# A change to a kernel

A Trainium2 kernel in raw Bass. Each change is traced through the code before it is run; then its result is given, and at the end why.

## The inputs

From the reference program:

~~~python
kernel_name = 'mk_early_fusion_d1_tok_img768_r4_66c0dc'
~~~

The reference program's inputs, by name, type and shape:

~~~text
x: float32 [16, 3, 128, 128]
txt: float32 [16, 32, 192]
L0_tok_conv_w: float32 [192, 3, 16, 16]
L0_tok_conv_b: float32 [192]
L0_tok_wq: float32 [192, 192]
L0_tok_bq: float32 [192]
L0_tok_wk: float32 [192, 192]
L0_tok_bk: float32 [192]
L0_tok_wv: float32 [192, 192]
L0_tok_bv: float32 [192]
L0_tok_wo: float32 [192, 192]
L0_tok_bo: float32 [192]
L0_attn_W_in: float32 [192, 768]
L0_attn_conv_w: float32 [4, 1, 384]
L0_attn_conv_b: float32 [384]
L0_attn_W_x: float32 [384, 80]
L0_attn_W_dt: float32 [48, 384]
L0_attn_b_dt: float32 [384]
L0_attn_A_log: float32 [384, 16]
L0_attn_D_param: float32 [384]
L0_attn_W_out: float32 [384, 192]
L0_ffn_w_in: float32 [1024, 192]
L0_ffn_g_in: float32 [192]
L0_ffn_w_out: float32 [192, 512]
L0_ffn_g_out: float32 [512]
~~~

## The kernel

This version passes the check below. Parts that the changes do not touch are left out, as marked.

~~~python
from contextlib import ExitStack
import math
import concourse.bass as bass
from concourse import mybir
F32 = mybir.dt.float32
BF16 = mybir.dt.bfloat16
ALU = mybir.AluOpType
ACT = mybir.ActivationFunctionType
AX = mybir.AxisListType
NB, NP, NT = 16, 64, 32
L = NP + NT
D = 192
F = 96
HEADS, HD = 12, 16
HPT = F // HD
KT = 6
PAIRS = NB // 2
GP = 512
DI, CT = 384, 3
NS = 16
RANK = 48
HB = NB // 2
HT = HB * L
FH = 512
KW = 4
MAGIC = 12582912.0
SMALL_T = 2.0 ** -8
LN_EPS, RMS_EPS, Q_EPS = 1e-5, 1e-6, 1e-5
HALF_LN_GUARD = 0.5 * 12.0 * math.log(10.0)
A_LOG_TOP = 80.0
QB = 4
QT = QB * L
NQ = NB // QB
PAIR = 2
BLOCK = NS // PAIR
QSTEPS = 3 * BLOCK
STEPS = NQ * QSTEPS
VRING, GRING = 6, 4
A_LOG_LOW = -80.0
EDGE_DECAY = 256.0
SCORES0_AT = 2
STEP = CT * QT
PW = PAIR * QT
VECTOR_C = (1, 4, 6)
MIXER = dict(stats=-34, root=-33, xn=-32, turn=-31, turned=-30, xi0=-30, xi1=-29, xi2=-29, tap0=-29, tap1=-28, tap2=-28,
             conv0=-28, conv1=-27, conv2=-26, z0=-15, z1=-14, z2=-13, tz0=-14, tz1=-13, tz2=-12, zs0=-13, zs1=-12, zs2=-11,
             tu=-25, us=-22, x=-22, x_out=-21, dt0=-21, dt1=-20, dt2=-19, dto0=-20, dto1=-19, dto2=-18, exps=-17, logs=-16,
             series_a=-15, series_b=-13, select=-14, larger=-11, total=-9, times_u=-8, later=-6, edges=-4)
FFN = dict(yg0=-15, yg1=-7, yg2=1, out0=2, out1=3, add0=3, add1=4, spread=5, root_in=6, center=6, gain_in=7, max_in=9,
           scale_in=10, quant_in=11, q1=12, q1_out=13, mean_square=23, scale_out=25, quant_out0=26, quant_out1=27,
           q2a=27, q2b=28, q2_out0=28, q2_out1=29, f2a=29, f2b=30, finish0=30, finish1=31)
for b in range(QB):
    FFN.update({"gate%d" % b: 13 + b, "tanh%d" % b: 14 + b, "silu%d" % b: 15 + b, "up%d" % b: 16 + b, "times%d" % b: 17 + b,
                "square%d" % b: 18 + b, "gain%d" % b: 19 + b, "max%d" % b: 21 + b})
AT = {(name, q): QSTEPS * q + r for q in range(1, NQ) for name, r in MIXER.items()}
AT.update({(name, q): QSTEPS * (q + 1) + r for q in range(NQ) for name, r in FFN.items()})
FIRST_MIXER = dict(stats=-6, root=-6, xn=-5, turn=-5, turned=-4, xi0=-3, xi1=-2, xi2=-2, tap0=0, tap1=0, tap2=1,
                   conv0=1, conv1=1, conv2=2, z0=12, z1=13, z2=14, tz0=13, tz1=14, tz2=15, zs0=14, zs1=15, zs2=16,
                   tu=3, us=5, x=5, x_out=6, dt0=6, dt1=7, dt2=8, dto0=7, dto1=8, dto2=9, exps=10, logs=11,
                   series_a=12, series_b=14, select=13, larger=15, total=18, times_u=19, later=21, edges=22)
AT.update({(name, 1): g for name, g in FIRST_MIXER.items()})
AT.update({("plus1", 0): 2, ("later1", 0): 2, ("times_u1", 0): 3, ("edges1", 0): 4,
           ("plus2", 0): 5, ("later2", 0): 7, ("times_u2", 0): 8, ("edges2", 0): 9})
FIRST_STEP, LAST_STEP = -6, STEPS + 32
def due(name, g):
    return [q for q in range(NQ) if AT.get((name, q)) == g]
SCALAR_WORK = dict(xn=4, turned=2, tap0=1, tap1=1, tap2=1, tz0=1, tz1=1, tz2=1, tu=2, x_out=1, dto0=2, dto1=2, dto2=2,
                   exps=2, logs=6, quant_in=4, q1_out=2, tanh0=1, tanh1=1, tanh2=1, tanh3=1, square0=1, square1=1,
                   square2=1, square3=1, quant_out0=2, quant_out1=2, q2_out0=2, q2_out1=2)
def scalar_work(g):
    return sum(n for name, n in SCALAR_WORK.items() for q in due(name, g))
PE_JOBS = (("turn", (("turn", 0), ("turn", 1))), ("xi0", (("xi", 0),)), ("xi1", (("xi", 1),)), ("xi2", (("xi", 2),)),
           ("z0", (("z", 0),)), ("z1", (("z", 1),)), ("z2", (("z", 2),)), ("x", (("x", 0),)),
           ("dt0", (("dt", 0),)), ("dt1", (("dt", 1),)), ("dt2", (("dt", 2),)), ("out0", (("out", 0),)), ("out1", (("out", 1),)),
           ("q1", (("q1", 0), ("q1", 1))),
           ("gate0", (("gate", 0),)), ("gate1", (("gate", 1),)), ("gate2", (("gate", 2),)), ("gate3", (("gate", 3),)),
           ("up0", (("up", 0),)), ("up1", (("up", 1),)), ("up2", (("up", 2),)), ("up3", (("up", 3),)),
           ("q2a", (("q2", 0), ("q2", 1))), ("q2b", (("q2", 2), ("q2", 3))), ("f2a", (("f2", 0),)), ("f2b", (("f2", 1),)))
LAST_READ = {"turn0": "turned", "turn1": "turned", "x0": "x_out", "q10": "q1_out", "q11": "q1_out",
             "q20": "q2_out0", "q21": "q2_out0", "q22": "q2_out1", "q23": "q2_out1", "f20": "finish0", "f21": "finish1"}
for i in range(QB):
    LAST_READ.update({"xi%d" % i: "conv%d" % i, "z%d" % i: "zs%d" % i, "dt%d" % i: "dto%d" % i, "out%d" % i: "add%d" % i,
                      "gate%d" % i: "silu%d" % i, "up%d" % i: "times%d" % i})
JOBS = [("turn", 0, 0), ("turn", 0, 1), ("xi", 0, 0), ("xi", 0, 1), ("xi", 0, 2), ("z", 0, 0), ("z", 0, 1), ("z", 0, 2),
        ("x", 0, 0), ("dt", 0, 0), ("dt", 0, 1), ("dt", 0, 2)]
FRONT_JOBS = len(JOBS)
for g in range(FIRST_STEP, LAST_STEP):
    for stage, jobs in PE_JOBS:
        for q in due(stage, g):
            JOBS += [(kind, q, i) for kind, i in jobs]
WIDE_FROM = JOBS.index(("out", NQ - 1, 0))
ORDINAL = {key: sum(k[0] == key[0] for k in JOBS[:i + 1]) for i, key in enumerate(JOBS)}
def banks_of_jobs():
    last, of, before = {}, {}, {}
    for i, key in enumerate(JOBS):
        open_ = range(6, 8) if i < FRONT_JOBS else range(5, 8) if i < WIDE_FROM else range(8)
        left = AT.get((LAST_READ["%s%d" % (key[0], key[2])], key[1]), FIRST_STEP - FRONT_JOBS + i)
        of[key] = min(open_, key=lambda k: last.get(k, (FIRST_STEP - 99, k)))
        before[key] = last[of[key]][2] if of[key] in last else None
        last[of[key]] = (left, i, key)
    return of, before
BANK_OF, BEFORE = banks_of_jobs()
def early_fusion(nc, x_cols, txt, cw, vec96, wq, wk, wv, wo, bo, vec128, w_in, w_xd, w_xbc, w_dt, w_out,
                 f_in, f_out, g_in, g_out, cst, out):
    bc_dram = nc.dram_tensor("bc_rows", (NQ, NS, 2, QT), F32).ap()
    with ExitStack() as ctx:
        def sb(name, shape, dt=F32):
            return ctx.enter_context(nc.sbuf_tensor(name, shape, dt))
        sems = {}
        def sem(name):
            if name not in sems:
                sems[name] = ctx.enter_context(nc.semaphore(name))
            return sems[name]
        CST = sb("cst_sb", [128, 262])
        ident, headmask = CST[:, 0:128], CST[0:F, 256:262]
        v128 = sb("v128", [128, 69])
        convw = v128[:, 0:12].rearrange("p (m k) -> p m k", k=KW)
        convb, bdt, dpar = v128[:, 12:15], v128[:, 15:18], v128[:, 18:21]
        alog = v128[:, 21:69]
        Aneg = sb("Aneg", [128, NS, CT])
        Ahalf = sb("Ahalf", [128, NS, CT])
        edge = sb("edge", [128, CT])
        guard = sb("guard", [128, 1])
        magic = sb("magic", [128, 2])
        minus_half = sb("minus_half", [128, QB])
        minus_one = sb("minus_one", [128, QB])
        eighth = sb("eighth", [128, 128])
        diagD = sb("diagD", [128, CT, 128])
        v96 = sb("v96", [F, 8])
        w_in_sb = sb("w_in_sb", [F, 2, 2 * DI])
        w_x_sb = sb("w_x_sb", [128, CT, F])
        w_dt_sb = sb("w_dt_sb", [RANK, DI])
        w_out_sb = sb("w_out_sb", [128, CT, D])
        f_in_q = sb("f_in_q", [F, 2, 2 * FH], BF16)
        f_out_q = sb("f_out_q", [128, 4, D], BF16)
        g_in_bc = sb("g_in_bc", [F, D])
        g_out_bc = sb("g_out_bc", [F, FH])
        bo_bc = sb("bo_bc", [NP, D])
        ones = sb("ones", [128, 128])
        wsum = sb("wsum", [128, 2])
        wmean = sb("wmean", [128, 2])
        wscale = sb("wscale", [128, 2])
        bst = sb("bst", [L, QB, 6])
        bmv = sb("bmv", [L, QB, 2])
        rstd = sb("rstd", [L, QB])
        nmr = sb("nmr", [L, QB])
        h = sb("h", [L, NB, D])
        bc = sb("bc", [128, BLOCK, PAIR, 2, QT])
        keep = sb("keep", [128, QT])
        SLOTS, RINGS = 0, 10 * STEP
        MIX = RINGS + (VRING + GRING) * PW
        REST = MIX + STEP + 2 * QB * D + QT
        BIG = REST + 7024
        big = sb("big", [128, BIG])
        used = [0]
        def carve(n, lanes=128, at=None):
            if at is not None:
                used[0] = at
            a = used[0]
            used[0] += n
            assert used[0] <= BIG, used[0]
            return big[0:lanes, a:a + n]
        def tile3(n=CT, at=None):
            return carve(n * QT, at=at).rearrange("p (m t) -> p m t", m=n)
        used[0] = SLOTS
        u, delta, later, du, sres = ([None, None] for _ in range(5))
# ... lines 167 to 170 left out
        pres = tile3(at=MIX)
        xn = carve(QB * D, L).rearrange("p (b c) -> p b c", b=QB)
# ... lines 173 to 202 left out
        y2T = carve(QB * 4 * L // 2).bitcast(BF16).rearrange("p (s g t) -> p s g t", s=QB, g=4)
        def part(slots, q, m=slice(0, CT)):
            return slots[q % 2][:, m]
        PS = ctx.enter_context(nc.psum_tensor("PS", [128, 8 * 512], F32))
        def bank(i, n=1):
            return PS[:, 512 * i:512 * (i + n)]
        y_sum = bank(0)[:, 0:QT]
        def states(g):
            return bank(1 + 2 * (g % 2), 2)[:, 0:PW]
        def state_of(g, e):
            return states(g)[:, QT * e:QT * (e + 1)]
        def place(g):
            return g // QSTEPS, g // BLOCK % CT, g % BLOCK
        def on_vector(g):
            return g % BLOCK in VECTOR_C
        def count(vector, g):
            return sum(on_vector(k) == vector for k in range(g + 1))
        def rows_of(g, s):
            return bc[:, g % BLOCK, :, s, :]
        def pair(ap):
            return ap.rearrange("p (e t) -> p e t", e=PAIR)
        values_out, turned_out = bank(4)[:, 0:HEADS * (HD + 1)], bank(4)[0:F, 256:512]
        project_out = bank(5)[0:NP, 0:2 * D]
        def job_bank(*key):
            return bank(BANK_OF[key])
        def job_here(engine, kind, q, i):
            engine.wait_ge(sem("job_" + kind), ORDINAL[kind, q, i])
        def job_left(engine, kind, q, i):
            engine.wait_ge(sem("left_" + kind), ORDINAL[kind, q, i])
        def released(engine, g):
            if on_vector(g):
                engine.wait_ge(sem("c_vector"), count(True, g))
            else:
                engine.wait_ge(sem("guarded"), count(False, g))
        def summed_ready(engine, g):
            if on_vector(g):
                engine.wait_ge(sem("c_vector"), count(True, g))
            else:
                engine.wait_ge(sem("c_pool"), count(False, g))
        def delta_of(q, m):
            return m + 1 if q == 0 else CT + q
        LOADS = {"x1": 1, "cw": 1, "v": 3, "qkv": 3, "wo": 2, "txt": 1, "ffn": 2, "mix": 5, "g": 2}
# ... lines 245 to 247 left out
            def load(name, dst, src):
                sp.dma_start(dst, src).then_inc(sem("ld_" + name), 16)
# ... lines 250 to 271 left out
            def store(q):
                sp.wait_ge(sem("left_f2"), ORDINAL["f2", q, 1])
                sp.dma_start(out[QB * q:QB * (q + 1)].rearrange("b l d -> l b d"),
                             h[:, QB * q:QB * (q + 1), :]).then_inc(sem("out_stored"), 16)
# ... lines 276 to 294 left out
        def _(pool):
            P = nc.gpsimd
            chain = [0]
            def link(ins):
                chain[0] += 1
                ins.then_inc(sem("pool_chain"), 1)
                pool.wait_ge(sem("pool_chain"), chain[0])
# ... lines 302 to 308 left out
            def block_keys(p):
                hf, c = p // 4, (p % 4) * 128
                pool.wait_ge(sem("qkv_sb"), 8 if hf == 0 else 12)
                if p >= 2:
                    pool.wait_ge(sem("s_ps"), p - 1)
                P.tensor_tensor(
                    kbd[:, p % 2],
                    kT[:, hf, :, c:c + 128].unsqueeze(2).broadcast_to([F, 2, HPT, 128]),
                    headmask.unsqueeze(1).unsqueeze(3).broadcast_to([F, 2, HPT, 128]),
                    ALU.mult).then_inc(sem("kbd_ready"), 1)
            def root(q):
                pool.wait_ge(sem("var_b"), q + 1)
                link(P.tensor_scalar(rstd[:, :], bmv[:, :, 1], 1.0, LN_EPS, ALU.mult, ALU.add))
                link(P.tensor_tensor(rstd[:, :], rstd[:, :], minus_half[0:L, :], ALU.pow))
                link(P.tensor_tensor(nmr[:, :], bmv[:, :, 0], rstd[:, :], ALU.mult))
                P.tensor_scalar(nmr[:, :], nmr[:, :], -1.0, 0.0, ALU.mult, ALU.add).then_inc(sem("norm_b"), 1)
            def series_a(q, m=slice(0, CT)):
                P.tensor_scalar(part(du, q, m), part(later, q, m), -0.5, 1.0, ALU.mult, ALU.add).then_inc(sem("half_series"), 1)
            def series_b(q, m=slice(0, CT)):
                P.tensor_tensor(part(du, q, m), part(du, q, m), part(later, q, m), ALU.mult).then_inc(sem("series_ready"), 1)
            def times_u(q, m=slice(0, CT)):
                pool.wait_ge(sem("delta_ready"), delta_of(q, m if q == 0 else 0))
                P.tensor_tensor(part(du, q, m), part(delta, q, m), part(u, q, m), ALU.mult).then_inc(sem("du_ready"), 1)
            def edges(q, m):
                pool.wait_ge(sem("later_ready"), CT * q + m + 1)
                pool.wait_ge(sem("du_ready"), delta_of(q, m))
                pool.wait_ge(sem("edge_ready"), 1)
                P.tensor_tensor(part(delta, q, m).rearrange("p (b l) -> p b l", b=QB)[:, :, 0], ones[:, 0:QB],
                                edge[:, m:m + 1].broadcast_to([128, QB]), ALU.mult).then_inc(sem("edges_in"), 1)
            def times_b(g):
                q, m, j = place(g)
                if m == 0:
                    pool.wait_ge(sem("bc_here%d" % j), 16 * (q + 1))
                if j == 0:
                    pool.wait_ge(sem("du_ready"), delta_of(q, m))
                if g >= VRING:
                    pool.wait_ge(sem("y_acc"), g - VRING + 1)
                P.tensor_tensor(pair(vR[:, g % VRING]), part(du, q, m).unsqueeze(1).broadcast_to([128, PAIR, QT]),
                                rows_of(g, 0), ALU.mult).then_inc(sem("v_ready"), 1)
            def times_c(g):
                pool.wait_ge(sem("guarded"), count(False, g))
                v = pair(vR[:, g % VRING])
                P.tensor_tensor(v, v, rows_of(g, 1), ALU.mult).then_inc(sem("c_pool"), 1)
            def root_in(q):
                S = st[:, q]
                pool.wait_ge(sem("var_ready"), q + 1)
                link(P.tensor_scalar(S[:, 2], dmv[:, q, :, 1], 1.0 + RMS_EPS, RMS_EPS * LN_EPS, ALU.mult, ALU.add))
                link(P.tensor_tensor(S[:, 2], S[:, 2], minus_half[0:L, :], ALU.pow))
            def center(q):
                if q:
                    job_here(pool, "q1", q - 1, 1)
                P.tensor_tensor(xq, h[:, QB * q:QB * (q + 1), :], dmv[:, q, :, 0:1].broadcast_to([L, QB, D]),
                                ALU.subtract).then_inc(sem("centered"), 1)
            def gain_in(q):
                pool.wait_ge(sem("ld_g"), 16 * LOADS["g"])
                pool.wait_ge(sem("centered"), q + 1)
                P.tensor_tensor(xq, xq, g_in_bc[:, :].unsqueeze(1).broadcast_to([L, QB, D]), ALU.mult
                                ).then_inc(sem("xg_ready"), 1)
            def scale_in(q):
                S = st[:, q]
                pool.wait_ge(sem("max_in"), q + 1)
                link(P.tensor_tensor(S[:, 4], S[:, 3], S[:, 2], ALU.mult))
                link(P.tensor_scalar(S[:, 4], S[:, 4], Q_EPS, 1.0, ALU.max, ALU.mult))
                link(P.tensor_tensor(S[:, 5], S[:, 4], minus_one[0:L, :], ALU.pow))
                link(P.tensor_tensor(S[:, 6], S[:, 5], S[:, 2], ALU.mult))
                P.tensor_scalar(S[:, 6], S[:, 6], 127.0, 0.0, ALU.mult, ALU.add).then_inc(sem("q1_scale"), 1)
                link(P.tensor_scalar(S[:, 8], S[:, 4], wmean[0:L, 0:1], 1.0 / 127.0, ALU.mult, ALU.mult))
                P.tensor_scalar(S[:, 18], S[:, 8], 0.5, 0.0, ALU.mult, ALU.add).then_inc(sem("half_scale"), 1)
                link(P.tensor_tensor(S[:, 17], S[:, 8], S[:, 8], ALU.mult))
                link(P.tensor_scalar(S[:, 17], S[:, 17], 0.5, 0.0, ALU.mult, ALU.add))
            def gain_out(q, b):
                pool.wait_ge(sem("sq_done"), QB * q + b + 1)
                P.tensor_tensor(yf[:, b], yf[:, b], g_out_bc[:, :], ALU.mult).then_inc(sem("yg_ready"), 1)
            def mean_square(q):
                S = st[:, q]
                pool.wait_ge(sem("sq_done"), QB * q + QB)
                link(P.tensor_tensor(S[:, 12], S[:, 17], S[:, 17], ALU.mult))
                link(P.tensor_tensor(S[:, 11], S[:, 12], S[:, 9], ALU.mult))
                link(P.tensor_scalar(S[:, 11], S[:, 11], 1.0 / FH, RMS_EPS, ALU.mult, ALU.add))
                link(P.tensor_tensor(S[:, 11], S[:, 11], minus_half[0:L, :], ALU.pow))
                link(P.tensor_tensor(S[:, 12], S[:, 11], S[:, 17], ALU.mult))
            def scale_out(q):
                S = st[:, q]
# ... lines 392 to 399 left out
            def beside(g):
                for q in due("root", g):
                    root(q)
                for q in due("series_a", g):
                    pool.wait_ge(sem("tt_ready"), delta_of(q, 0))
                    series_a(q)
                for q in due("series_b", g):
                    pool.wait_ge(sem("half_series"), delta_of(q, 0))
                    series_b(q)
                for q in due("times_u", g):
# ... lines 410 to 456 left out
        def _(pe):
            def mm(o_, l_, r_, start, stop):
                return pe.matmul(o_, l_, r_, start=start, stop=stop)
            pe.wait_ge(sem("ld_cw"), 16 * LOADS["cw"])
# ... lines 461 to 470 left out
            pe.wait_ge(sem("wsum_ready"), 1)
            mm(bank(7)[:, 0:2], ones[:, :], wsum[:, :], True, True).then_inc(sem("wsum_ps"), 1)
            pe.wait_ge(sem("ld_qkv"), 16 * LOADS["qkv"])
            at = 4
# ... lines 475 to 511 left out
            def turn_prob(p):
                pe.wait_ge(sem("p_ready"), p + 1)
                if p:
                    pe.wait_ge(sem("pT_sb"), p)
                for g in range(6):
                    ins = pe.transpose(bank(2, 2)[:, 128 * g:128 * g + 128], prob[:, p % 2, 128 * g:128 * g + 128],
                                       ident)
                ins.then_inc(sem("pT_ps"), 1)
# ... lines 520 to 532 left out
            def turn_out(p):
                pe.wait_ge(sem("ao_ready"), p + 1)
                if p:
                    pe.wait_ge(sem("aoT_sb"), p)
                for m in range(2):
                    ins = pe.transpose(turned_out[:, 128 * m:128 * m + 128], ao[:, p % 2, F * m:F * (m + 1)], ident)
                ins.then_inc(sem("aoT_ps"), 1)
# ... lines 540 to 550 left out
            issued = [0]
            def begin(*key):
                assert JOBS[issued[0]] == key, (JOBS[issued[0]], key)
                issued[0] += 1
                before = BEFORE[key]
                if before:
                    job_left(pe, *before)
                elif JOBS.index(key) >= WIDE_FROM:
                    pe.wait_ge(sem("yg_done"), CT * NQ)
                elif BANK_OF[key] == 5:
                    pe.wait_ge(sem("h_sb"), PAIRS)
                return job_bank(*key)
            def done(ins, kind):
                ins.then_inc(sem("job_" + kind), 1)
            def turn(q):
                pe.wait_ge(sem("xn_ready"), q + 1)
                for m in range(2):
                    o_ = begin("turn", q, m)
                    for b in range(QB):
                        ins = pe.transpose(o_[0:F, L * b:L * b + L], xn[:, b, F * m:F * (m + 1)], ident[0:L, 0:L])
                    done(ins, "turn")
            def in_proj(kind, q, j):
                if q == 0 and kind == "xi" and j == 0:
                    pe.wait_ge(sem("ld_mix"), 16 * LOADS["mix"])
                job_left(pe, "turn", q, 1)
                o_ = begin(kind, q, j)
                c = 128 * j + (DI if kind == "z" else 0)
                for m in range(2):
                    ins = mm(o_[:, 0:QT], w_in_sb[:, m, c:c + 128], xnT[:, m, :], m == 0, m == 1)
                done(ins, kind)
            def x_proj(q):
                pe.wait_ge(sem("u_ready"), q + 1)
                o_ = begin("x", q, 0)
                for m in range(CT):
                    ins = mm(o_[0:F, 0:QT], w_x_sb[:, m, :], part(u, q, m), m == 0, m == CT - 1)
                done(ins, "x")
            def dt_proj(q, m):
                job_left(pe, "x", q, 0)
                o_ = begin("dt", q, m)
                done(mm(o_[:, 0:QT], w_dt_sb[:, 128 * m:128 * m + 128], xd, True, True), "dt")
            def out_proj(q, j):
                pe.wait_ge(sem("yg_done"), CT * (q + 1))
                o_ = begin("out", q, j)
                for b2 in range(2):
                    t = L * (2 * j + b2)
                    for m in range(CT):
                        ins = mm(o_[0:L, D * b2:D * b2 + D], part(sres, q, m)[:, t:t + L], w_out_sb[:, m, :],
                                 m == 0, m == CT - 1)
                done(ins, "out")
            def turn_q1(q, j):
                pe.wait_ge(sem("q1_ready"), 2 * q + j + 1)
                o_ = begin("q1", q, j)[0:F, 0:4 * L].rearrange("p (b m t) -> p b m t", b=2, m=2)
                for b in range(2):
                    for m in range(2):
                        ins = pe.transpose(o_[:, b, m, :], xq[:, 2 * j + b, F * m:F * (m + 1)], ident[0:L, 0:L])
                done(ins, "q1")
            def ffn_in(kind, q, b):
                job_left(pe, "q1", q, b // 2)
                o_ = begin(kind, q, b)
                c = FH if kind == "gate" else 0
                for m in range(2):
                    ins = mm(o_[0:L, :], qTb[:, b, m, :], f_in_q[:, m, c:c + FH], m == 0, m == 1)
                done(ins, kind)
            def turn_q2(q, b):
                pe.wait_ge(sem("q2_ready"), QB * q + b + 1)
                o_ = begin("q2", q, b)
                for g in range(4):
                    ins = pe.transpose(o_[:, L * g:L * (g + 1)], yq[:, b, 128 * g:128 * g + 128], ident[0:L, 0:L])
                done(ins, "q2")
            def ffn_out(q, j):
                job_left(pe, "q2", q, 2 * j + 1)
                o_ = begin("f2", q, j)
                for b2 in range(2):
                    for g in range(4):
                        ins = mm(o_[0:L, D * b2:D * b2 + D], y2T[:, 2 * j + b2, g, :], f_out_q[:, g, :],
                                 g == 0, g == 3)
                done(ins, "f2")
            def sum_y(g):
                q, m, j = place(g)
                if j == 0:
                    if g:
                        pe.wait_ge(sem("yg_done"), g // BLOCK)
                    pe.matmul(y_sum, diagD[:, m, :], part(u, q, m), start=True, stop=False, skip_group_check=True)
                summed_ready(pe, g)
                for e in range(PAIR):
                    ins = pe.matmul(y_sum, eighth[:, :], vR[:, g % VRING, QT * e:QT * (e + 1)], start=False, stop=True,
                                    skip_group_check=True)
                ins.then_inc(sem("y_acc"), 1)
            def beside(g):
                for q in due("turn", g):
                    turn(q)
                for kind in ("xi", "z"):
                    for j in range(CT):
                        for q in due("%s%d" % (kind, j), g):
                            in_proj(kind, q, j)
                for q in due("x", g):
                    x_proj(q)
                for m in range(CT):
                    for q in due("dt%d" % m, g):
                        dt_proj(q, m)
                for j in range(2):
                    for q in due("out%d" % j, g):
                        out_proj(q, j)
                for q in due("q1", g):
                    turn_q1(q, 0)
                    turn_q1(q, 1)
                for kind in ("gate", "up"):
                    for b in range(QB):
                        for q in due("%s%d" % (kind, b), g):
                            ffn_in(kind, q, b)
                for q in due("q2a", g):
                    turn_q2(q, 0)
                    turn_q2(q, 1)
# ... lines 664 to 709 left out
        def _(act):
            A = nc.scalar
# ... lines 712 to 716 left out
            at = 0
            def evac(dst, bias):
                nonlocal at
                act.wait_ge(sem("qkv_ps"), at + 1)
                A.activation(dst, bank(at % 8)[0:F, :], ACT.Identity, bias=bias).then_inc(sem("qkv_sb"), 1)
                at += 1
            for hf in range(2):
# ... lines 724 to 731 left out
            for hf in range(2):
                for s in range(2):
                    act.wait_ge(sem("qkv_ps"), at + 1)
                    for par in range(2):
                        lanes = slice(64 * par, 64 * par + 64)
                        b0 = 8 * hf + 4 * s
                        ins = A.activation(
                            vbd[lanes, b0:b0 + 4, :, 17 * par:17 * par + HD],
                            bank(at % 8)[lanes, 0:4 * F].rearrange("p (b g c) -> p b g c", b=4, g=6), ACT.Copy)
                    ins.then_inc(sem("qkv_sb"), 1)
                    at += 1
            def normed(q):
                act.wait_ge(sem("norm_b"), q + 1)
                if q:
                    job_here(act, "turn", q - 1, 1)
                for b in range(QB):
                    ins = A.activation(xn[:, b, :], h[:, QB * q + b, :], ACT.Identity, bias=nmr[:, b:b + 1],
                                       scale=rstd[:, b:b + 1])
                ins.then_inc(sem("xn_ready"), 1)
            def turned(q):
                for m in range(2):
                    job_here(act, "turn", q, m)
                    A.activation(xnT[:, m, :], job_bank("turn", q, m)[0:F, 0:QT], ACT.Copy).then_inc(sem("left_turn"), 1)
            def first_tap(q, j):
                job_here(act, "xi", q, j)
                if q >= 2:
                    act.wait_ge(sem("y_acc"), QSTEPS * (q - 2) + BLOCK * j + 1)
                    act.wait_ge(sem("du_ready"), delta_of(q - 2, j))
                A.activation(part(u, q, j), job_bank("xi", q, j)[:, 0:QT], ACT.Identity, bias=convb[:, j:j + 1],
                             scale=convw[:, j, KW - 1:KW]).then_inc(sem("tap_ready"), 1)
            def tanh_z(q, j):
                job_here(act, "z", q, j)
                if q >= 2:
                    job_here(act, "out", q - 2, 1)
                A.activation(part(sres, q, j), job_bank("z", q, j)[:, 0:QT], ACT.Tanh, scale=0.5).then_inc(sem("tz_ready"), 1)
            def tanh_u(q):
                job_left(act, "xi", q, CT - 1)
                if q >= 2:
                    act.wait_ge(sem("v_ready"), QSTEPS * (q - 1))
                A.activation(part(du, q), part(u, q), ACT.Tanh, scale=0.5).then_inc(sem("tu_ready"), 1)
            def x_out(q):
                job_here(act, "x", q, 0)
                if q:
                    act.wait_ge(sem("bc_stored"), 32 * q)
                A.activation(xdbc[:, :], job_bank("x", q, 0)[0:F, 0:QT], ACT.Identity, scale=0.5).then_inc(sem("left_x"), 1)
                job_left(act, "x", q, 0)
                for s in range(2):
                    act.dma_start(bc_dram[q, :, s, :], xdbc[64 + NS * s:64 + NS * (s + 1), :]
                                  ).then_inc(sem("bc_stored"), 16)
            def dt_out(q, m):
                job_here(act, "dt", q, m)
                if q:
                    act.wait_ge(sem("delta_ready"), delta_of(q - 1, CT - 1))
                A.activation(pres[:, m, :], job_bank("dt", q, m)[:, 0:QT], ACT.Relu, bias=bdt[:, m:m + 1])
                A.activation(part(later, q, m), job_bank("dt", q, m)[:, 0:QT], ACT.Abs, bias=bdt[:, m:m + 1]
                             ).then_inc(sem("left_dt"), 1)
            def exps(q, m=slice(0, CT)):
                job_left(act, "dt", q, m if q == 0 else CT - 1)
                A.activation(part(later, q, m), part(later, q, m), ACT.Exp, scale=-1.0).then_inc(sem("tt_ready"), 1)
            def logs(q, m=slice(0, CT)):
                act.wait_ge(sem("tt_ready"), delta_of(q, m if q == 0 else 0))
                A.activation(part(delta, q, m), part(later, q, m), ACT.Ln, bias=1.0).then_inc(sem("lg_ready"), 1)
            def decay(g):
                q, m, j = place(g)
                if j == 0:
                    act.wait_ge(sem("edges_in"), CT * q + m + 1)
                if g >= 2:
                    released(act, g - 2)
                for e in range(PAIR):
                    ins = A.activation(state_of(g, e), part(delta, q, m), ACT.Exp, scale=Aneg[:, PAIR * j + e, m:m + 1])
                ins.then_inc(sem("a_ready"), 1)
# ... lines 803 to 812 left out
            def quant_in(q):
                act.wait_ge(sem("q1_scale"), q + 1)
                for b in range(QB):
                    ins = A.activation(xq[:, b, :], xq[:, b, :], ACT.Identity, bias=magic[0:L, 0:1],
                                       scale=st[:, q, 6, b:b + 1])
                    if b % 2:
                        ins.then_inc(sem("q1_ready"), 1)
            def q1_out(q):
                if q:
                    job_here(act, "up", q - 1, QB - 1)
                for j in range(2):
                    job_here(act, "q1", q, j)
                    A.activation(qTb[:, 2 * j:2 * j + 2].rearrange("p b m t -> p (b m t)"),
                                 job_bank("q1", q, j)[0:F, 0:4 * L], ACT.Identity, bias=magic[0:F, 1:2]
                                 ).then_inc(sem("left_q1"), 1)
            def tanh_gate(q, b):
                job_here(act, "gate", q, b)
                if b == 0:
                    act.wait_ge(sem("half_scale"), q + 1)
                if q:
                    job_here(act, "q2", q - 1, b)
                A.activation(sg[:, b, :], job_bank("gate", q, b)[0:L, :], ACT.Tanh, scale=st[:, q, 18, b:b + 1]
                             ).then_inc(sem("tg_ready"), 1)
            def square(q, b):
                job_left(act, "up", q, b)
                if QB * q + b >= 2:
                    act.wait_ge(sem("sq_done"), QB * q + b - 1)
                A.activation(sq[:, b % 2], yf[:, b, :], ACT.Square, accum_out=st[:, q, 9, b:b + 1]
                             ).then_inc(sem("sq_done"), 1)
            def quant_out(q, b):
                act.wait_ge(sem("q2_scale"), q + 1)
                job_left(act, "up", q, QB - 1)
                A.activation(yq[:, b, :], yf[:, b, :], ACT.Identity, bias=magic[0:L, 0:1], scale=st[:, q, 15, b:b + 1]
                             ).then_inc(sem("q2_ready"), 1)
            def q2_out(q, b):
                if q and b == 0:
                    job_here(act, "f2", q - 1, 1)
                job_here(act, "q2", q, b)
                A.activation(y2T[:, b].rearrange("p g t -> p (g t)"), job_bank("q2", q, b)[:, 0:4 * L], ACT.Identity,
                             bias=magic[:, 1:2]).then_inc(sem("left_q2"), 1)
            def beside(g):
                for q in due("xn", g):
                    normed(q)
                for q in due("turned", g):
                    turned(q)
                for j in range(CT):
                    for q in due("tap%d" % j, g):
                        first_tap(q, j)
                for j in range(CT):
                    for q in due("tz%d" % j, g):
                        tanh_z(q, j)
                for q in due("tu", g):
                    tanh_u(q)
                for q in due("x_out", g):
                    x_out(q)
                for m in range(CT):
                    for q in due("dto%d" % m, g):
                        dt_out(q, m)
                for q in due("exps", g):
                    exps(q)
                for q in due("logs", g):
                    logs(q)
                for q in due("quant_in", g):
                    quant_in(q)
# ... lines 877 to 944 left out
            for g in range(LAST_STEP):
                if g + 1 < STEPS:
                    decay(g + 1)
                upto = min(STEPS, g + (1 if scalar_work(g) >= 4 else 3), guarded + 2)
                while guarded < upto:
                    guards(guarded)
# ... lines 951 to 953 left out
        def _(dve):
            V = nc.vector
            chain = [0]
            def link(ins):
                chain[0] += 1
                ins.then_inc(sem("dve_chain"), 1)
                dve.wait_ge(sem("dve_chain"), chain[0])
            V.memset(ones[:, :], 1.0)
            V.memset(guard[:, :], HALF_LN_GUARD)
            V.memset(magic[:, 0:1], MAGIC)
            V.memset(magic[:, 1:2], -MAGIC)
            link(V.memset(keep[:, :], 1.0))
            link(V.memset(keep[:, :].rearrange("p (b l) -> p b l", b=QB)[:, :, L - 1:L], 0.0))
            link(V.memset(wsum[:, :], 0.0))
            dve.wait_ge(sem("ld_v"), 16 * LOADS["v"])
            av = Aneg[:, :, :].rearrange("p n m -> p (n m)")
            V.tensor_scalar(av, alog, A_LOG_TOP, A_LOG_LOW, ALU.min, ALU.max).then_inc(sem("alog_ready"), 1)
            for m in range(CT):
                V.tensor_scalar(diagD[:, m, :], ident, dpar[:, m:m + 1], 0.25, ALU.mult, ALU.mult)
            V.tensor_scalar(eighth[:, :], ident, 0.125, None, ALU.mult)
            dve.wait_ge(sem("ld_ffn"), 16 * LOADS["ffn"])
            V.tensor_reduce(wsum[0:F, 0:1], f_in_raw, AX.X, ALU.add, apply_absolute_value=True)
            V.tensor_reduce(wsum[:, 1:2], f_out_raw, AX.X, ALU.add, apply_absolute_value=True
                            ).then_inc(sem("wsum_ready"), 1)
            dve.wait_ge(sem("expA"), 1)
            link(V.tensor_scalar(av, av, -1.0, None, ALU.mult))
            V.tensor_scalar(Ahalf[:, :, :].rearrange("p n m -> p (n m)"), av, 0.5, None, ALU.mult)
            link(V.tensor_reduce(edge[:, :], Aneg[:, :, :].rearrange("p n m -> p m n"), AX.X, ALU.max))
            link(V.reciprocal(edge[:, :], edge[:, :]))
            V.tensor_scalar(edge[:, :], edge[:, :], -EDGE_DECAY, None, ALU.mult).then_inc(sem("edge_ready"), 1)
            dve.wait_ge(sem("wsum_ps"), 1)
            V.tensor_scalar(wmean[:, 0:1], bank(7)[:, 0:1], 1.0 / (2 * FH * D), Q_EPS, ALU.mult, ALU.max)
            V.tensor_scalar(wmean[:, 1:2], bank(7)[:, 1:2], 1.0 / (FH * D), Q_EPS, ALU.mult, ALU.max
                            ).then_inc(sem("wmean_ready"), 1)
            dve.wait_ge(sem("wmean_ready"), 1)
            link(V.reciprocal(wscale[:, :], wmean[:, :]))
            for raw, n, lanes, i, quantized in ((f_in_raw, 2048, F, 0, f_in_q[:, :, :]), (f_out_raw, 768, 128, 1, f_out_q[:, :, :])):
                tmp = f_tmp[0:lanes, 0:n]
                link(V.tensor_scalar(tmp, raw, wscale[0:lanes, i:i + 1], MAGIC, ALU.mult, ALU.add))
                link(V.tensor_scalar(tmp, tmp, MAGIC, -1.0, ALU.subtract, ALU.max))
                link(V.tensor_scalar(quantized.rearrange("p m n -> p (m n)"), tmp, 1.0, None, ALU.min))
            dve.wait_ge(sem("ld_wo"), 16 * LOADS["wo"])
            def softmax_in(p):
# ... lines 997 to 1006 left out
            def softmax_out(p):
                ov = values_out.rearrange("p (h c) -> p h c", c=HD + 1)
                dve.wait_ge(sem("o_ps"), p + 1)
                link(V.reciprocal(rden[:, p % 2, :], ov[:, :, HD]))
                if p >= 2:
                    dve.wait_ge(sem("aoT_ps"), p - 1)
                V.tensor_tensor(ao[:, p % 2].rearrange("p (h d) -> p h d", d=HD), ov[:, :, 0:HD],
                                rden[:, p % 2, :].unsqueeze(2).broadcast_to([128, HEADS, HD]), ALU.mult
                                ).then_inc(sem("ao_ready"), 1)
            def add_bo(p):
                dve.wait_ge(sem("wo_ps"), p + 1)
                V.tensor_tensor(h[0:NP, 2 * p:2 * p + 2, :], project_out.rearrange("p (b c) -> p b c", b=2),
                                bo_bc[:, :].unsqueeze(1).broadcast_to([NP, 2, D]), ALU.add).then_inc(sem("h_sb"), 1)
            def spread_b(q):
                if q == 0:
# ... lines 1022 to 1030 left out
                ins.then_inc(sem("var_b"), 1)
            def conv(q, j):
                job_here(dve, "xi", q, j)
                xi = job_bank("xi", q, j)[:, 0:QT].rearrange("p (b l) -> p b l", b=QB)
                xv = part(u, q, j).rearrange("p (b l) -> p b l", b=QB)
                dve.wait_ge(sem("tap_ready"), CT * q + j + 1)
                for s in range(1, KW):
                    ins = V.scalar_tensor_tensor(xv[:, :, s:L], xi[:, :, 0:L - s], convw[:, j, KW - 1 - s:KW - s],
                                                 xv[:, :, s:L], ALU.mult, ALU.add)
                    if s < KW - 1:
                        link(ins)
                ins.then_inc(sem("left_xi"), 1)
            def silu_z(q, j):
                job_here(dve, "z", q, j)
                dve.wait_ge(sem("tz_ready"), CT * q + j + 1)
                V.scalar_tensor_tensor(part(sres, q, j), part(sres, q, j), 1.0, job_bank("z", q, j)[:, 0:QT],
                                       ALU.add, ALU.mult).then_inc(sem("left_z"), 1)
            def silu_u(q):
                dve.wait_ge(sem("tu_ready"), q + 1)
                V.scalar_tensor_tensor(part(u, q), part(du, q), 1.0, part(u, q), ALU.add, ALU.mult
                                       ).then_inc(sem("u_ready"), 1)
            def select(q, m=slice(0, CT)):
                dve.wait_ge(sem("lg_ready"), delta_of(q, m if q == 0 else 0))
                V.scalar_tensor_tensor(part(delta, q, m), part(later, q, m), SMALL_T, part(delta, q, m),
                                       ALU.is_ge, ALU.mult).then_inc(sem("selected"), 1)
            def larger(q, m=slice(0, CT)):
                dve.wait_ge(sem("selected"), delta_of(q, m if q == 0 else 0))
                dve.wait_ge(sem("series_ready"), delta_of(q, m if q == 0 else 0))
                V.tensor_tensor(part(delta, q, m), part(du, q, m), part(delta, q, m), ALU.max).then_inc(sem("softplus_t"), 1)
            def total(q, m=slice(0, CT)):
                dve.wait_ge(sem("softplus_t"), delta_of(q, m if q == 0 else 0))
                V.tensor_tensor(part(delta, q, m), pres[:, m, :], part(delta, q, m), ALU.add).then_inc(sem("delta_ready"), 1)
            def sum_later(q, m):
                dve.wait_ge(sem("delta_ready"), delta_of(q, m))
                V.tensor_tensor_scan(part(later, q, m)[:, ::-1], keep[:, ::-1], part(delta, q, m)[:, ::-1],
                                     0.0, ALU.mult, ALU.add).then_inc(sem("later_ready"), 1)
            def scan(g):
                h_ = states(g)
                dve.wait_ge(sem("a_ready"), g + 1)
                dve.wait_ge(sem("v_ready"), g + 1)
                V.tensor_tensor_scan(h_, h_, vR[:, g % VRING], 0.0, ALU.mult, ALU.add).then_inc(sem("scan_done"), 1)
            def guard_states(g):
                dve.wait_ge(sem("g_ready"), g + 1)
                dve.wait_ge(sem("scan_done"), g + 1)
                if on_vector(g):
                    V.scalar_tensor_tensor(states(g), gR[:, g % GRING], 1.0, states(g), ALU.add, ALU.mult
                                           ).then_inc(sem("guarded_here"), 1)
                else:
                    V.scalar_tensor_tensor(vR[:, g % VRING], gR[:, g % GRING], 1.0, states(g), ALU.add, ALU.mult
                                           ).then_inc(sem("guarded"), 1)
            def times_c(g):
                dve.wait_ge(sem("guarded_here"), count(True, g))
                dve.wait_ge(sem("bc_here%d" % (g % BLOCK)), 16 * (g // QSTEPS + 1))
                V.tensor_tensor(pair(vR[:, g % VRING]), pair(states(g)), rows_of(g, 1), ALU.mult).then_inc(sem("c_vector"), 1)
            def gate(q, m):
                dve.wait_ge(sem("y_acc"), QSTEPS * q + BLOCK * (m + 1))
                job_left(dve, "z", q, m)
                V.tensor_tensor(part(sres, q, m), y_sum, part(sres, q, m), ALU.mult).then_inc(sem("yg_done"), 1)
            def add_out(q, j):
                b = QB * q + 2 * j
                job_here(dve, "out", q, j)
                V.tensor_tensor(h[:, b:b + 2, :], job_bank("out", q, j)[0:L, 0:2 * D].rearrange("p (b c) -> p b c", b=2),
                                h[:, b:b + 2, :], ALU.add).then_inc(sem("left_out"), 1)
            def spread(q):
                job_left(dve, "out", q, 1)
                for b in range(QB):
                    ins = V.bn_stats(dst[:, b, :], h[:, QB * q + b, :])
                link(ins)
                for b in range(QB):
                    ins = V.bn_aggr(dmv[:, q, b, :], dst[:, b, :])
                ins.then_inc(sem("var_ready"), 1)
            def max_in(q):
                dve.wait_ge(sem("xg_ready"), q + 1)
                V.tensor_reduce(st[:, q, 3], xq, AX.X, ALU.max, apply_absolute_value=True).then_inc(sem("max_in"), 1)
            def silu_gate(q, b):
                dve.wait_ge(sem("tg_ready"), QB * q + b + 1)
                V.scalar_tensor_tensor(sg[:, b, :], sg[:, b, :], 1.0, job_bank("gate", q, b)[0:L, :], ALU.add, ALU.mult
                                       ).then_inc(sem("left_gate"), 1)
            def times_up(q, b):
                job_here(dve, "up", q, b)
                job_left(dve, "gate", q, b)
                if q:
                    dve.wait_ge(sem("q2_ready"), QB * (q - 1) + b + 1)
                V.tensor_tensor(yf[:, b, :], job_bank("up", q, b)[0:L, :], sg[:, b, :], ALU.mult).then_inc(sem("left_up"), 1)
            def max_out(q, b):
                dve.wait_ge(sem("yg_ready"), QB * q + b + 1)
                V.tensor_reduce(st[:, q, 10, b:b + 1], yf[:, b, :], AX.X, ALU.max, apply_absolute_value=True
                                ).then_inc(sem("max_done"), 1)
            def finish(q, j):
                job_here(dve, "f2", q, j)
                dve.wait_ge(sem("out_scale"), q + 1)
                for b2 in range(2):
                    b = 2 * j + b2
                    ins = V.scalar_tensor_tensor(h[:, QB * q + b, :], job_bank("f2", q, j)[0:L, D * b2:D * b2 + D],
                                                 st[:, q, 16, b:b + 1], h[:, QB * q + b, :], ALU.mult, ALU.add)
                ins.then_inc(sem("left_f2"), 1)
# ... lines 1127 to 1218 left out
    def tiles(w, k):
        w = np.asarray(w)
        return np.ascontiguousarray(w.reshape(k, w.shape[0] // k, -1).transpose(1, 0, 2))
    def cols(v, k):
        v = np.asarray(v)
        return v.reshape(k, -1).T
# ... lines 1225 to 1256 left out
def kernel(**inputs):
# ... lines 1258 to 1263 left out
    for name, a in _lay_out(**inputs).items():
        a = _np.ascontiguousarray(a)
        arrays[f"in_{name}_dram"] = a
        args.append(nc.dram_tensor(f"in_{name}_dram", a.shape, _mybir.dt.from_np(a.dtype), kind="ExternalInput").ap())
    out = nc.dram_tensor("out_0_dram", (16, 96, 192), _mybir.dt.float32, kind="ExternalOutput").ap()
# ... lines 1269 to 1272 left out
~~~

## The check

Each version is built for the chip and then run in the instruction-level simulator with its race detector on. The run must end, and the outputs must be finite and agree with the reference within bounds. A version can fail by a data race, a semaphore race, a deadlock, NaN or inf, wrong values, a read of memory that it has not written, or a refusal by the build. The simulator fills memory that was never written with NaN and refuses most reads of bytes that still belong to an earlier tile.

## Change 1, to the kernel above

~~~diff
--- before.py
+++ after.py
@@ -43,8 +43,8 @@
 PW = PAIR * QT
 VECTOR_C = (1, 4, 6)
 MIXER = dict(stats=-34, root=-33, xn=-32, turn=-31, turned=-30, xi0=-30, xi1=-29, xi2=-29, tap0=-29, tap1=-28, tap2=-28,
-             conv0=-28, conv1=-27, conv2=-26, z0=-15, z1=-14, z2=-13, tz0=-14, tz1=-13, tz2=-12, zs0=-13, zs1=-12, zs2=-11,
-             tu=-25, us=-22, x=-22, x_out=-21, dt0=-21, dt1=-20, dt2=-19, dto0=-20, dto1=-19, dto2=-18, exps=-17, logs=-16,
+             cv0=-28, cv1=-27, cv2=-26, uo0=-27, uo1=-26, uo2=-25, z0=-15, z1=-14, z2=-13, tz0=-14, tz1=-13, tz2=-12, zs0=-13, zs1=-12, zs2=-11,
+             tu=-24, us=-22, x=-22, x_out=-21, dt0=-21, dt1=-20, dt2=-19, dto0=-20, dto1=-19, dto2=-18, exps=-17, logs=-16,
              series_a=-15, series_b=-13, select=-14, larger=-11, total=-9, times_u=-8, later=-6, edges=-4)
 FFN = dict(yg0=-15, yg1=-7, yg2=1, out0=2, out1=3, add0=3, add1=4, spread=5, root_in=6, center=6, gain_in=7, max_in=9,
            scale_in=10, quant_in=11, q1=12, q1_out=13, mean_square=23, scale_out=25, quant_out0=26, quant_out1=27,
@@ -55,7 +55,7 @@
 AT = {(name, q): QSTEPS * q + r for q in range(1, NQ) for name, r in MIXER.items()}
 AT.update({(name, q): QSTEPS * (q + 1) + r for q in range(NQ) for name, r in FFN.items()})
 FIRST_MIXER = dict(stats=-6, root=-6, xn=-5, turn=-5, turned=-4, xi0=-3, xi1=-2, xi2=-2, tap0=0, tap1=0, tap2=1,
-                   conv0=1, conv1=1, conv2=2, z0=12, z1=13, z2=14, tz0=13, tz1=14, tz2=15, zs0=14, zs1=15, zs2=16,
+                   cv0=1, cv1=1, cv2=2, uo0=1, uo1=2, uo2=3, z0=12, z1=13, z2=14, tz0=13, tz1=14, tz2=15, zs0=14, zs1=15, zs2=16,
                    tu=3, us=5, x=5, x_out=6, dt0=6, dt1=7, dt2=8, dto0=7, dto1=8, dto2=9, exps=10, logs=11,
                    series_a=12, series_b=14, select=13, larger=15, total=18, times_u=19, later=21, edges=22)
 AT.update({(name, 1): g for name, g in FIRST_MIXER.items()})
@@ -64,13 +64,14 @@
 FIRST_STEP, LAST_STEP = -6, STEPS + 32
 def due(name, g):
     return [q for q in range(NQ) if AT.get((name, q)) == g]
-SCALAR_WORK = dict(xn=4, turned=2, tap0=1, tap1=1, tap2=1, tz0=1, tz1=1, tz2=1, tu=2, x_out=1, dto0=2, dto1=2, dto2=2,
+SCALAR_WORK = dict(xn=4, turned=2, tap0=1, tap1=1, tap2=1, uo0=1, uo1=1, uo2=1, tz0=1, tz1=1, tz2=1, tu=2, x_out=1, dto0=2, dto1=2, dto2=2,
                    exps=2, logs=6, quant_in=4, q1_out=2, tanh0=1, tanh1=1, tanh2=1, tanh3=1, square0=1, square1=1,
                    square2=1, square3=1, quant_out0=2, quant_out1=2, q2_out0=2, q2_out1=2)
 def scalar_work(g):
     return sum(n for name, n in SCALAR_WORK.items() for q in due(name, g))
 PE_JOBS = (("turn", (("turn", 0), ("turn", 1))), ("xi0", (("xi", 0),)), ("xi1", (("xi", 1),)), ("xi2", (("xi", 2),)),
            ("z0", (("z", 0),)), ("z1", (("z", 1),)), ("z2", (("z", 2),)), ("x", (("x", 0),)),
+           ("cv0", (("cv", 0),)), ("cv1", (("cv", 1),)), ("cv2", (("cv", 2),)),
            ("dt0", (("dt", 0),)), ("dt1", (("dt", 1),)), ("dt2", (("dt", 2),)), ("out0", (("out", 0),)), ("out1", (("out", 1),)),
            ("q1", (("q1", 0), ("q1", 1))),
            ("gate0", (("gate", 0),)), ("gate1", (("gate", 1),)), ("gate2", (("gate", 2),)), ("gate3", (("gate", 3),)),
@@ -79,7 +80,7 @@
 LAST_READ = {"turn0": "turned", "turn1": "turned", "x0": "x_out", "q10": "q1_out", "q11": "q1_out",
              "q20": "q2_out0", "q21": "q2_out0", "q22": "q2_out1", "q23": "q2_out1", "f20": "finish0", "f21": "finish1"}
 for i in range(QB):
-    LAST_READ.update({"xi%d" % i: "conv%d" % i, "z%d" % i: "zs%d" % i, "dt%d" % i: "dto%d" % i, "out%d" % i: "add%d" % i,
+    LAST_READ.update({"xi%d" % i: "tap%d" % i, "cv%d" % i: "uo%d" % i, "z%d" % i: "zs%d" % i, "dt%d" % i: "dto%d" % i, "out%d" % i: "add%d" % i,
                       "gate%d" % i: "silu%d" % i, "up%d" % i: "times%d" % i})
 JOBS = [("turn", 0, 0), ("turn", 0, 1), ("xi", 0, 0), ("xi", 0, 1), ("xi", 0, 2), ("z", 0, 0), ("z", 0, 1), ("z", 0, 2),
         ("x", 0, 0), ("dt", 0, 0), ("dt", 0, 1), ("dt", 0, 2)]
@@ -126,6 +127,7 @@
         minus_one = sb("minus_one", [128, QB])
         eighth = sb("eighth", [128, 128])
         diagD = sb("diagD", [128, CT, 128])
+        diagW = sb("diagW", [128, CT, KW, 128])
         v96 = sb("v96", [F, 8])
         w_in_sb = sb("w_in_sb", [F, 2, 2 * DI])
         w_x_sb = sb("w_x_sb", [128, CT, F])
@@ -578,6 +580,16 @@
                 for m in range(2):
                     ins = mm(o_[:, 0:QT], w_in_sb[:, m, c:c + 128], xnT[:, m, :], m == 0, m == 1)
                 done(ins, kind)
+            def conv(q, j):
+                if q == 1:
+                    pe.wait_ge(sem("taps_set"), 1)
+                job_left(pe, "xi", q, j)
+                o_ = begin("cv", q, j)[:, 0:QT].rearrange("p (b l) -> p b l", b=QB)
+                xi = pres[:, j].rearrange("p (b l) -> p b l", b=QB)
+                for s in range(KW):
+                    ins = pe.matmul(o_[:, :, s:L], diagW[:, j, KW - 1 - s, :], xi[:, :, 0:L - s], start=s == 0,
+                                    stop=s == KW - 1, skip_group_check=True)
+                done(ins, "cv")
             def x_proj(q):
                 pe.wait_ge(sem("u_ready"), q + 1)
                 o_ = begin("x", q, 0)
@@ -645,6 +657,9 @@
                             in_proj(kind, q, j)
                 for q in due("x", g):
                     x_proj(q)
+                for j in range(CT):
+                    for q in due("cv%d" % j, g):
+                        conv(q, j)
                 for m in range(CT):
                     for q in due("dt%d" % m, g):
                         dt_proj(q, m)
@@ -754,18 +769,29 @@
                     A.activation(xnT[:, m, :], job_bank("turn", q, m)[0:F, 0:QT], ACT.Copy).then_inc(sem("left_turn"), 1)
             def first_tap(q, j):
                 job_here(act, "xi", q, j)
+                A.activation(part(u, q, j), job_bank("xi", q, j)[:, 0:QT], ACT.Identity, bias=convb[:, j:j + 1],
+                             scale=convw[:, j, KW - 1:KW]).then_inc(sem("tap_ready"), 1)
+            def xi_out(q, j):
+                job_here(act, "xi", q, j)
+                act.wait_ge(sem("delta_ready"), delta_of(q - 1, CT - 1))
+                A.activation(pres[:, j, :], job_bank("xi", q, j)[:, 0:QT], ACT.Copy).then_inc(sem("left_xi"), 1)
+            def u_out(q, j):
+                job_here(act, "cv", q, j)
                 if q >= 2:
                     act.wait_ge(sem("y_acc"), QSTEPS * (q - 2) + BLOCK * j + 1)
                     act.wait_ge(sem("du_ready"), delta_of(q - 2, j))
-                A.activation(part(u, q, j), job_bank("xi", q, j)[:, 0:QT], ACT.Identity, bias=convb[:, j:j + 1],
-                             scale=convw[:, j, KW - 1:KW]).then_inc(sem("tap_ready"), 1)
+                A.activation(part(u, q, j), job_bank("cv", q, j)[:, 0:QT], ACT.Identity, bias=convb[:, j:j + 1]
+                             ).then_inc(sem("left_cv"), 1)
             def tanh_z(q, j):
                 job_here(act, "z", q, j)
                 if q >= 2:
                     job_here(act, "out", q - 2, 1)
                 A.activation(part(sres, q, j), job_bank("z", q, j)[:, 0:QT], ACT.Tanh, scale=0.5).then_inc(sem("tz_ready"), 1)
             def tanh_u(q):
-                job_left(act, "xi", q, CT - 1)
+                if q == 0:
+                    job_left(act, "xi", q, CT - 1)
+                else:
+                    job_left(act, "cv", q, CT - 1)
                 if q >= 2:
                     act.wait_ge(sem("v_ready"), QSTEPS * (q - 1))
                 A.activation(part(du, q), part(u, q), ACT.Tanh, scale=0.5).then_inc(sem("tu_ready"), 1)
@@ -857,7 +883,10 @@
                     turned(q)
                 for j in range(CT):
                     for q in due("tap%d" % j, g):
-                        first_tap(q, j)
+                        xi_out(q, j)
+                for j in range(CT):
+                    for q in due("uo%d" % j, g):
+                        u_out(q, j)
                 for j in range(CT):
                     for q in due("tz%d" % j, g):
                         tanh_z(q, j)
@@ -971,6 +1000,10 @@
             for m in range(CT):
                 V.tensor_scalar(diagD[:, m, :], ident, dpar[:, m:m + 1], 0.25, ALU.mult, ALU.mult)
             V.tensor_scalar(eighth[:, :], ident, 0.125, None, ALU.mult)
+            for m in range(CT):
+                for k in range(KW):
+                    ins = V.tensor_scalar(diagW[:, m, k, :], ident, convw[:, m, k:k + 1], None, ALU.mult)
+            ins.then_inc(sem("taps_set"), 1)
             dve.wait_ge(sem("ld_ffn"), 16 * LOADS["ffn"])
             V.tensor_reduce(wsum[0:F, 0:1], f_in_raw, AX.X, ALU.add, apply_absolute_value=True)
             V.tensor_reduce(wsum[:, 1:2], f_out_raw, AX.X, ALU.add, apply_absolute_value=True
~~~

### Trace

1. The hunks in order.
 a. `MIXER`: `conv*` becomes `cv*` (-28, -27, -26), `uo*` (-27, -26, -25) is added, and `tu` moves from -25 to -24.
 b. `FIRST_MIXER`, used for q=1: `cv0=1, cv1=1, cv2=2, uo0=1, uo1=2, uo2=3`. `tap0=0, tap1=0, tap2=1` stay.
 c. `SCALAR_WORK` gains `uo*`. `PE_JOBS` gains `cv*` after `x`. `LAST_READ` maps xi to `tap` and cv to `uo`.
 d. New SBUF tensor `diagW` [128, 3, 4, 128] fp32.
 e. PE gains `conv(q, j)`, called after x and before dt. It reads `pres` and `diagW` and increments `job_cv`.
 f. ACT: `first_tap` loses two waits. New `xi_out` writes `pres` and increments `left_xi`. New `u_out` writes u and increments `left_cv`. `tanh_u` waits on `left_cv` for q>=1.
 g. ACT `beside` calls `xi_out` for `tap`, then `u_out` for `uo`.
 h. DVE fills `diagW` and increments `taps_set` once.

2. Space. The 4-byte words per partition are CST 262, v128 69, Aneg and Ahalf 96, edge, guard, magic and the two minus tensors 14, eighth 128, diagD 384 and v96 8, which make 961. The weights are 1536+288+384+576 = 2784, for 3745. The bf16 weights take 1024+384, for 5153. The rows g_in, g_out and bo take 192+512+192, for 6049. ones and the three w tensors bring 6183, the statistics 40 bring 6223, h 3072 brings 9295, bc 8*2*2*384 = 12288 brings 21583, and keep 384 brings 21967. For big, RINGS = 11520, MIX = 19200, REST = 19200+1152+1536+384 = 22272, and BIG = 29296. The total is 51263 words, 205052 bytes. diagW adds 6144, giving 211196, against about 208 KiB usable. The margin is about 1,600 bytes before padding. The declarations of `st`, `dmv` and `dst` are not printed. They may be carved from big, and would take roughly 1.5 KB if they were separate. The sum is tight but does not decide.

3. Job order. At one g, `PE_JOBS` lists turn, xi, z, x, cv, dt. PE `beside` runs turn, xi/z, x, cv, dt. At g=1 only cv0 and cv1 of these are due, and both orders give j=0 then 1. The assert in `begin` holds. For q=0 there is no cv key, since `AT` starts MIXER at q=1 and the front JOBS have none. Ordinals of cv for q=1 are 1, 2, 3, matching the increments of `left_cv`.

4. Is the PE convolution right? For s=0, `start=True` covers all 384 columns with `diagW[:, j, 3]`. For s=1..3 the output is `[:, :, s:L]` and the source is `[:, :, 0:L - s]` with tap 3-s, as in the DVE form. The first matmul clears the bank's bits and sets them on its columns, so the later ones add. The bias comes in `u_out`. Operands are fp32 SBUF into one PSUM bank. The values are sound.

5. diagW writes come after the wait on `ld_v` and beside reads of the same `ident` by diagD. The last of 12 writes increments `taps_set`. VectorE is a strict FIFO and the PE waits for 1 before its first read at q=1. Nothing overwrites diagW later.

6. Are two engines incrementing `left_xi` a race? DVE `conv(0, j)`, presumably called from unprinted front code, supplies 1..3; ACT supplies 4 onward. `xi_out(1, 0)` waits for `delta_ready` 3, which lies downstream of u of q=0, hence of all three DVE increments. The ordering holds.

7. That same wait has to be placed in time. `xi_out` has
 `act.wait_ge(sem("delta_ready"), delta_of(q - 1, CT - 1))`.
 For q=1, `delta_of(0, 2)` = 3. It protects `pres[:, 2]`, which `total(0, 2)` reads. The only printed increment of `delta_ready` is in `total`: one for each m when q=0. When does the third occur?

8. The schedule for q=0 holds `("plus1", 0): 2, ("later1", 0): 2, ("times_u1", 0): 3, ("edges1", 0): 4` and `("plus2", 0): 5, ("later2", 0): 7, ("times_u2", 0): 8`. There is no `("total", 0)` key. In MIXER, `total` is what precedes `times_u`, `later` and `edges`, and it is the step that adds `pres`. So "plus2" reads as `total(0, 2)` at DVE step 5. DVE's calling lines are left out; this rests on the names and the dependencies. The old use agrees: `dt_out(1, 0)` carries the same wait for 3 and is due at `dto0=7`, after step 5.

9. By hand on ACT. The loop is `for g in range(LAST_STEP): if g + 1 < STEPS: decay(g + 1)`, then guards, then the step's side work. Before it, decay(0) must have run. At g=0, decay(1) brings `a_ready` to 2. Then `beside(0)` finds `tap0` and `tap1` of q=1 due at 0 and calls `xi_out(1, 0)`. It waits for `delta_ready` >= 3. At that point only `total(0, 0)` is certainly done, since `edges(0, 0)` needed it for decay(0). ACT cannot issue decay(2) from here.

10. By hand on DVE. `scan(g)` waits for `a_ready` >= g+1. scan(0) and scan(1) can pass, and scan(2) needs 3. plus1 at step 2 may run, giving `delta_ready` 2. plus2 at step 5 stands behind the scans for steps 2 and above. `guard_states` also needs `g_ready` from ACT, which is blocked. So `delta_ready` stays below 3: ACT waits on DVE step 5, and DVE waits on ACT step 1's decay. The cycle closes unless the hidden DVE loop ran plus2 several steps early.

11. Could the old code have had such a wait at step 0? `first_tap(1, j)` waited only on `job_xi`, since its other waits were under `q >= 2`. The wait at step 0 is therefore new.

12. Later trips. For q=2, total(1) is at step 18 and `tap0` is at 48-29 = 19, so the wait is satisfied. For q=3, total(2) is at 39 and tap0 at 43. Only q=1 is misplaced.

13. Is pres protected from `dt_out(q)` overwriting it while the PE convolves? dt_out follows `job_dt`, x, `u_ready`, `tu_ready` and `left_cv` 3q, hence all cv matmuls of q. This holds.

14. u slot reuse: `u_out` keeps the `y_acc` and `du_ready` waits for q>=2, and `first_tap` is left for q=0, where they never applied. `tanh_u(1)` at step 3 follows uo2 at step 3 in ACT's own order and waits on `left_cv`. Sound.

15. Weighing. Values, job order, semaphores and space close, the last narrowly. The wait for `delta_ready` 3 in `xi_out(1, 0)` at ACT step 0 depends on a DVE addition scheduled at step 5, behind scans that need further decays from ACT. It does not depend on timing, so it would be met on every schedule. The forecast is a deadlock near the first steps, with some doubt left by the unprinted loops.

Verdict before the run: it deadlocks (chance of passing: 10 in 100).

### Result

The version deadlocked.

~~~text
DeadlockException: Deadlock detected!
simulate(): machine quiescent with 10 timeline(s) still parked — deadlock:
  Core 0: DVE waits for ACT, ACT waits for DVE.
  Core 0: DVE is stuck at I-3610 (EventSemaphore, just before kernel.py:1104): a_ready (Sem205) is 2 and must be >= 3. ACT I-2502 (Activation, kernel.py:827) would add 1, but comes 4 instructions after I-2496, where ACT is stuck; 93 more instructions would add to it.
  Core 0: ACT is stuck at I-2496 (Activation, kernel.py:777): delta_ready (Sem136) is 1 and must be >= 3. DVE I-3618 (TensorTensor, kernel.py:1095) would add 1, but comes 5 instructions after I-3610, where DVE is stuck; 4 more instructions would add to it.
  Core 0: PL is stuck at I-253 (TensorTensor, kernel.py:353): guarded (Sem141) is 1 and must be >= 2. DVE I-3623 (TensorScalarPtr, kernel.py:1112) would add 1, but comes 8 instructions after I-3610, where DVE is stuck; 58 more instructions would add to it.
  Core 0: SP is stuck at I-87 (EventSemaphore, just before kernel.py:287): bc_stored (Sem112) is 32 and must be >= 64. ACT I-2548 (DMACopy, kernel.py:805) would add 16, but comes 37 instructions after I-2496, where ACT is stuck; 5 more instructions would add to i
~~~

## Trying a fix

Steps 7 to 10 found it. ACT I-2496 is the `xi_out` write of `pres`, needing `delta_ready` 3 with 1 there; DVE I-3610 needs `a_ready` 3 with 2. A repair must drop `pres` staging; `part(u, q, j)`, free at the old tap's time, serves instead.

~~~diff
--- before.py
+++ after.py
@@ -586,5 +586,5 @@
                 job_left(pe, "xi", q, j)
                 o_ = begin("cv", q, j)[:, 0:QT].rearrange("p (b l) -> p b l", b=QB)
-                xi = pres[:, j].rearrange("p (b l) -> p b l", b=QB)
+                xi = part(u, q, j).rearrange("p (b l) -> p b l", b=QB)
                 for s in range(KW):
                     ins = pe.matmul(o_[:, :, s:L], diagW[:, j, KW - 1 - s, :], xi[:, :, 0:L - s], start=s == 0,
@@ -774,11 +774,10 @@
             def xi_out(q, j):
                 job_here(act, "xi", q, j)
-                act.wait_ge(sem("delta_ready"), delta_of(q - 1, CT - 1))
-                A.activation(pres[:, j, :], job_bank("xi", q, j)[:, 0:QT], ACT.Copy).then_inc(sem("left_xi"), 1)
-            def u_out(q, j):
-                job_here(act, "cv", q, j)
                 if q >= 2:
                     act.wait_ge(sem("y_acc"), QSTEPS * (q - 2) + BLOCK * j + 1)
                     act.wait_ge(sem("du_ready"), delta_of(q - 2, j))
+                A.activation(part(u, q, j), job_bank("xi", q, j)[:, 0:QT], ACT.Copy).then_inc(sem("left_xi"), 1)
+            def u_out(q, j):
+                job_here(act, "cv", q, j)
                 A.activation(part(u, q, j), job_bank("cv", q, j)[:, 0:QT], ACT.Identity, bias=convb[:, j:j + 1]
                              ).then_inc(sem("left_cv"), 1)
~~~

`xi_out(1, j)` no longer waits on `total(0, 2)`. The moved `y_acc` and `du_ready` waits guard the u slot as in the old tap. `left_xi` orders the PE read after the staging write, and `job_cv` orders the `u_out` overwrite after that read. No space is added. The doubt is `uo0` sharing step 1 with `cv0`, the hidden loops, and the never-run accumulation into shifted columns. A pass is likelier than not. Chance of passing: 77 in 100.

The patched version passed the check.

The run confirms that staging in `part(u, q, j)` breaks the cycle, and that `uo0` in step 1 and the shifted accumulation hold in the simulator; it was not run on a chip. The patch cures the fault and keeps the PE convolution. It gives up `pres` as a separate staging buffer: for q of 2 or more, the u slot must be free at the tap, two steps before `u_out` for j=0 and 1 and three for j=2. The try's "must drop `pres` staging" is too strong: the cycle needs only that the wait for `total(0, 2)` no longer stands ahead of the decays that DVE needs first, so a q=1 schedule with later taps and later dependent steps is another possible repair. `dt_out` still guards `pres`.

## Why change 1 failed

The rule comes from the code and the message: each engine meets its waits in program order, and each one's increment lies behind the other's wait. A chip would hang too; the Trainium skill's page on debugging hangs names unsatisfiable semaphore waits as a usual cause. Before the change, `first_tap(1, j)` wrote `u` and waited for nothing from q=0's softplus, and `dt_out(1, 0)`, the first q=1 writer of `pres`, was due at step 7.

The trace in hindsight. The trace's forecast was right. Step 10 errs in "plus1 at step 2 may run, giving `delta_ready` 2": the message shows 1, with the next increment, I-3618, behind the wait at I-3610. The finding stands, since either value is below 3. Step 8 inferred from key names and from `dt_out` that plus2 is `total(0, 2)`, because DVE's calling lines are left out. The result fits that and closes step 10's doubt about a hidden loop running plus2 early.

Step 6 leaned on `delta_ready` 3, which the patched version no longer waits for there. Its ordering still holds: ACT's `tanh_u(0)` waits for `left_xi` 3, and q=0's x projection, and so decay(0), depends on it. Step 2's size for the unprinted statistics tensors was a guess, but the program ran in the simulator, so the space sufficed.

To carry over. When a change gives a job on a hand-made step schedule a new wait, for a new buffer or for any other reason, compare its step with the step of the increment it needs, for the first trip separately. Check whether the producing engine can reach that increment while it needs nothing more from the waiting engine, directly or through others, than what that engine has already issued.
